# A change to a kernel

A Trainium2 kernel in raw Bass. Each change is traced through the code before it is run; then its result is given, and at the end why.

## The inputs

From the reference program:

~~~python
kernel_name = 'mk_conv_preact_d4_conv_nchw32_r2_b2d618'
~~~

The reference program's inputs, by name, type and shape:

~~~text
x: float32 [4, 32, 256, 256]
L0_conv_weight: float32 [32, 32, 3, 3]
L0_conv_bias: float32 [32]
L1_conv_weights1: float32 [32, 32, 32, 32]
L1_conv_weights2: float32 [32, 32, 32, 32]
L2_conv_conv_w: float32 [32, 32]
L2_conv_conv_b: float32 [32]
L3_conv_conv_w: float32 [1152, 201]
L3_conv_bn_gamma: float32 [1152]
L3_conv_bn_beta: float32 [1152]
L3_conv_bn_mean: float32 [1152]
L3_conv_bn_var: float32 [1152]
~~~

## The kernel

This version passes the check below. Parts that the changes do not touch are left out, as marked.

~~~python
from contextlib import ExitStack
import concourse.bass as bass
from concourse import mybir
ALU = mybir.AluOpType
ACT = mybir.ActivationFunctionType
AX = mybir.AxisListType
F32 = mybir.dt.float32
BF16 = mybir.dt.bfloat16
F32R = mybir.dt.float32r
ds = bass.ds
B, C, H, W = 4, 32, 256, 256
P = 128
HO, WO = H // 2, W // 2
PW = WO + 2
IMG_N = (HO + 2) * PW
MODES = 32
RT = 4
NT = HO // RT
TILE = RT * WO
NPOOL = 5
KW = 52
TAPS3 = 9
FEAT = C * 3
EPS = 1e-5
NCH, CR = 8, 16
CN = CR * WO
L1PE = NT + 8 + 2
NPAIR = NT // 2
RP = 2 * RT
STRIP = (RP + 2) * PW
ARENA = 24064
LINKS = 152
WR_DONE = (1, 0, 4, 6, 2, 3, 5, 7)
WR_DVE = (1, 4, 6)
MIX_ROWS = 20
MAXV = 127.0
MAGIC = 12582912.0
MAX_ROWS = [(0, 0), (0, 2), (2, 0), (2, 2), (1, 0), (1, 2), (0, 1), (2, 1), (1, 1)]
CST = {}
# ... lines 40 to 44 left out
CST_N = _n
def shifts(radius, m, n):
    found = [(d, 2 * d + m - n + radius) for d in (-1, 0, 1)]
    found = [(d, k) for d, k in found if 0 <= k <= 2 * radius]
    return found[0][0], found[0][1], len(found)
def pool_windows(parity):
    return [(i * H // NPOOL - parity + 1) // 2 for i in range(NPOOL)]
def build(nc, x, w0, b0, w2, b2, mixw, w3a, w3b, bn, cst, out):
    with ExitStack() as ctx:
        def sb(name, n, dt=F32):
            return ctx.enter_context(nc.sbuf_tensor(name, [P, n], dt))
        def sem(name):
            return ctx.enter_context(nc.semaphore(name))
# ... lines 58 to 60 left out
        img = sb("img", IMG_N)
        consts = sb("consts", CST_N)
        w0q = sb("w0q", 288, BF16)
        taps0 = sb("taps0", 9 * P, BF16)
        w2r = sb("w2r", P)
        w3h = [sb(f"w3h{k}", 9 * P, F32R) for k in range(2)]
        w3l = [sb(f"w3l{k}", 9 * P, F32R) for k in range(2)]
        bnst = sb("bnst", NT * 6)
        small = sb("small", 160)
        psum = ctx.enter_context(nc.psum_tensor("psum", [P, 8, 512], F32))
        SMALL_BANK = 6
        gn_dram = nc.dram_tensor("gn_dram", (P, IMG_N), F32, kind="Internal").ap()
        mx_dram = nc.dram_tensor("mx_dram", (TAPS3, HO * WO), F32, kind="Internal").ap()
        grid = img[:, :].rearrange("p (r w) -> p r w", w=PW)
        def rows(r, n, c=1, w=WO):
            return grid[:, ds(r, n), c:c + w]
        def tile4(ap):
            return ap.rearrange("p (r w) -> p r w", w=WO)
        def cs(name, p0=0, p1=P):
            return consts[p0:p1, CST[name][0]:CST[name][1]]
        def wk(off, n, p0=0, p1=P):
            return work[p0:p1, off:off + n]
        used = [0]
        def col(n=1):
            used[0] += n
            assert used[0] <= 160
            return small[:, used[0] - n:used[0]]
# ... lines 88 to 95 left out
        zero = sb("zero", 64)
        def wkr(off, n):
            return workr[:, off:off + n]
        xa = [wk(4096 * k, 4096) for k in range(2)]
        junk = [wk(8192 + 2048 * k, 2048).bitcast(BF16) for k in range(2)]
        bnrow = [wk(1152 * k, 1152) for k in range(8)]
        zrow = wk(9216, 1152)
        w3_raw = [wk(12288 + 1152 * k, 1152) for k in range(2)]
        w0f = wk(14592, 288)
        q16 = work[:, 0:IMG_N // 2].bitcast(BF16)
        qgrid = q16.rearrange("p (r w) -> p r w", w=PW)
        ybuf = [wk(8450 + 2048 * k, 2048) for k in range(2)]
# ... lines 108 to 132 left out
        s2_t = wk(11700, 2 * 8 * PW)
        f1_t = wk(13784, 2 * TILE)
        f2_t = wk(14808, 2 * TILE)
        feath = [[wkr(15832 + TILE * (4 * k + f), TILE) for f in range(2)] for k in range(2)]
        featl = [[wkr(15832 + TILE * (4 * k + 2 + f), TILE) for f in range(2)] for k in range(2)]
        pd_t = [wk(19928 + 512 * k, 512) for k in range(6)]
        acc_t = [wk(23000 + 512 * k, 512) for k in range(2)]
        mxt = wk(19928, 512)
        mz = wk(20440, 512)
        s_const, s_fill = sem("s_const"), sem("s_fill")
        s_xa = [sem(f"s_xa{k}") for k in range(2)]
        s_minmax, s_sums = sem("s_minmax"), sem("s_sums")
        s_mom0, s_mom0ps, s_var0, s_root0 = sem("s_mom0"), sem("s_mom0ps"), sem("s_var0"), sem("s_root0")
        s_amax, s_amaxps, s_adiag, s_adps = sem("s_amax"), sem("s_amaxps"), sem("s_adiag"), sem("s_adps")
        s_bnrow, s_bnvar, s_bnroot, s_w3, s_biasrow = (sem("s_bnrow"), sem("s_bnvar"), sem("s_bnroot"),
                                                       sem("s_w3"), sem("s_biasrow"))
# ... lines 149 to 162 left out
        s_gn3, s_gnd = sem("s_gn3"), sem("s_gnd")
        s_mxp, s_mxr, s_mxz, s_mxd = sem("s_mxp"), sem("s_mxr"), sem("s_mxz"), sem("s_mxd")
        s_striph, s_stripl, s_ones = sem("s_striph"), sem("s_stripl"), sem("s_ones")
        s_inr = [sem(f"s_inr{k}") for k in range(2)]
        s_ins, s_inm, s_half, s_fmax, s_hi, s_lo, s_two = (sem("s_ins"), sem("s_inm"), sem("s_half"), sem("s_fmax"),
                                                           sem("s_hi"), sem("s_lo"), sem("s_two"))
        s_y3, s_pd, s_acc = sem("s_y3"), sem("s_pd"), sem("s_acc")
        s_out = [sem(f"s_out{k}") for k in range(2)]
        s_held, s_res, s_ident = sem("s_held"), sem("s_res"), sem("s_ident")
        def hold(eng, s, value):
            eng.wait_ge(s, value)
            eng.sem_inc(s_held, 1)
        V, A, G, T = nc.vector, nc.scalar, nc.gpsimd, nc.tensor
        sbk = psum[:, SMALL_BANK, :]
        class Chain:
            def __init__(self, eng, s, base):
                self.eng, self.s, self.base, self.n = eng, s, base, 0
            def __call__(self, ins):
                self.n += 1
                ins.then_inc(self.s, 1)
                self.eng.wait_ge(self.s, self.base + self.n)
        block = ctx.enter_context(nc.Block())
        @block.sync
        def _(sp):
            for dst, src in ((consts[:, :], cst), (w0f, w0), (b0c, b0), (w2r[:, :], w2), (b2c, b2),
                             (w3_raw[0][0:FEAT + TAPS3, :], w3a), (w3_raw[1][0:FEAT, :], w3b)):
                sp.dma_start(dst, src).then_inc(s_const, 16)
            chunks = x.rearrange("b p (i n) -> p b i n", n=4096)
            sp.sem_inc(s_minmax, 2)
# ... lines 192 to 201 left out
            sp.wait_ge(s_zero, 1)
            sp.dma_start(mx_dram.rearrange("a n -> (a n)").rearrange("(p n) -> p n", p=P), zrow).then_inc(s_mx0, 16)
            sp.wait_ge(s_w3, 1)
            sp.dma_start(w3_raw[0][105:106, :], bnrow[5][96:97, :]).then_inc(s_biasrow, 16)
            sp.wait_ge(s_biasrow, 16)
            sp.wait_ge(s_mx0, 16)
            with sp.Fori(0, B) as b:
                for e in range(NCH):
                    sp.wait_ge(s_res, b * NT + (4 * e + 4))
                    sp.dma_start(rows(1 + CR * e, CR),
                                 x[b, :, CN * e:CN * (e + 1)].rearrange("p (r w) -> p r w", w=WO)
                                 ).then_inc(s_x[e], 16)
                for k in range(2):
                    hold(sp, s_out[k], b * (8 * NT) + 1)
                for k in range(8):
                    if k == 2:
                        hold(sp, s_l1pe, b * L1PE + (NT + 8))
                    if k == 4:
# ... lines 220 to 226 left out
                    for d in range(2):
                        sp.dma_start(mixed2[64 * s:64 * s + 64, 512 * d:512 * d + 512],
                                     mixed[64 * d:64 * d + 64, :]).then_inc(s_dup, 16)
                for e in range(NCH):
                    sp.wait_ge(s_gn3, b * NCH + (e + 1))
                    r0 = 0 if e == 0 else 1 + CR * e
                    r1 = HO + 2 if e == NCH - 1 else 1 + CR * (e + 1)
                    sp.dma_start(gn_dram[:, r0 * PW:r1 * PW], img[:, r0 * PW:r1 * PW]).then_inc(s_gnd, 16)
                byq = gn_dram.rearrange("(q c) n -> c q n", q=4)
                def load_rows(u8):
                    for jj in range(3):
                        m2, off = (0, 1) if jj == 1 else (1, jj // 2)
                        sp.dma_start(
                            s1_t[32 * jj:32 * jj + 32, :].rearrange("p (q n) -> p q n", q=2)[:, :, 0:9 * PW - 2],
                            byq[:, 2 * m2:2 * m2 + 2, ds(u8 * PW + off, 9 * PW - 2)]).then_inc(s_ins, 16)
                    for i in range(3):
                        m1, off = (0, PW) if i == 1 else (1, PW * (i // 2))
                        sp.dma_start(
                            s2_t[32 * i:32 * i + 32, :].rearrange("p (q n) -> p q n", q=2),
                            byq[:, m1:m1 + 3:2, ds(u8 * PW + off, 8 * PW)]).then_inc(s_ins, 16)
                def load_pixels(u8, k):
                    for n in range(4):
                        sp.dma_start(r_t[k][32 * n:32 * n + 32, :].rearrange("p (q n) -> p q n", q=4),
                                     byq[:, :, ds(u8 * PW, 9 * PW)]).then_inc(s_inr[k], 16)
                def load_maxima(u8):
                    sp.dma_start(f1_t[FEAT:FEAT + TAPS3, :], mx_dram[:, ds(u8 * WO, RP * WO)]).then_inc(s_inm, 16)
                def load_next(j, p):
                    u8 = j * (2 * RP) + RP * (p + 1)
                    hold(sp, s_fmax, b * NT + j * 4 + (2 * p + 2))
                    load_rows(u8)
                    hold(sp, s_pd, b * (9 * NT) + j * 36 + (18 * p + 18))
                    load_pixels(u8, (p + 1) % 2)
                    hold(sp, s_hi, b * (2 * NT) + j * 8 + (4 * p + 4))
                    hold(sp, s_lo, b * (2 * NT) + j * 8 + (4 * p + 4))
                    load_maxima(u8)
                hold(sp, s_gnd, b * (16 * NCH) + 16 * NCH)
                load_rows(0)
                load_pixels(0, 0)
                sp.wait_ge(s_mxz, b + 1)
                for n, (i, jj) in enumerate(MAX_ROWS):
                    q, r0, c0 = 2 * (jj != 1) + (i != 1), int(i == 0), int(jj == 0)
                    sp.dma_start(mx_dram[n].rearrange("(r w) -> r w", w=WO)[r0:HO, c0:WO],
                                 mz[0:HO - r0, q * WO:q * WO + WO - c0]).then_inc(s_mxd, 16)
                hold(sp, s_mxd, b * (16 * TAPS3) + 16 * TAPS3)
                sp.wait_ge(s_ones, b + 1)
                load_maxima(0)
                with sp.Fori(0, NPAIR // 2 - 1) as j:
                    load_next(j, 0)
                    load_next(j, 1)
# ... lines 276 to 279 left out
        def _(pe):
            def bank(n):
                return psum[:, n, :]
            def image_row(r):
                return img[:, r * PW + 1:r * PW + 1 + WO]
            pe.sem_inc(s_t0, 2)
            pe.wait_ge(s_const, 16 * 7)
            pe.wait_ge(s_mom0, 1)
            T.matmul(sbk[:, 0:8], cs("group"), st8, start=True, stop=True).then_inc(s_mom0ps, 1)
            pe.wait_ge(s_amax, 1)
            T.transpose(sbk[0:2, 128:256], amax2, cs("ident")).then_inc(s_amaxps, 1)
            pe.wait_ge(s_adiag, 1)
            T.matmul(sbk[:, 256:258], ones_row[0:2, :], adiag[0:2, :], start=True, stop=True).then_inc(s_adps, 1)
            pe.wait_ge(s_biasrow, 16)
            def group_stats(b, g):
                pe.wait_ge(s_gnin, b * 3 + (g + 1))
                T.matmul(sbk[:, 0:2], cs("group"), mv, start=True, stop=True).then_inc(s_gnps, 1)
            with pe.Fori(0, B) as b:
                with pe.Fori(0, NCH) as e:
                    for v in range(4):
                        if v == 0:
                            pe.wait_ge(s_q, b * (NCH + 1) + e + 1)
                        if v == 3:
                            pe.wait_ge(s_q, b * (NCH + 1) + e + 2)
                        pe.wait_ge(s_t0, b * NT + e * 4 + (v + 1))
                        for s in range(9):
                            mm = T.matmul(bank(v % 2), taps0[:, P * s:P * s + P],
                                          qgrid[:, ds(e * CR + (v * RT + s // 3), RT), s % 3:s % 3 + WO],
                                          start=(s == 0), stop=(s == 8))
                        mm.then_inc(s_conv0, 1)
                group_stats(b, 0)
                pe.wait_ge(s_x1, b * NT + (NT + 2))
                for g in range(NT):
                    if g >= 4:
                        pe.wait_ge((s_l1act, s_l1dve)[g % 2], b * 20 + (g // 2 - 1))
                    for r in range(RT):
                        mm = T.transpose(bank(2 + g % 4)[:, P * r:P * r + P], image_row(RT * g + r + 1), cs("ident"))
                    mm.then_inc(s_l1pe, 1)
                dw = cs("dftw").rearrange("p (m f) -> p m f", m=2)
                for g in range(8):
# ... lines 320 to 325 left out
                    for c in range(8):
                        for m2 in range(2):
                            at = (64 * m2 + 32 * m1 + c0 + c) * HO
                            mm = T.matmul(bank(2 + g % 4)[:, 64 * c:64 * c + 64], xt[:, at:at + HO], dw[:, m2, :],
                                          start=(m2 == 0), stop=(m2 == 1))
                    mm.then_inc(s_l1pe, 1)
                pe.wait_ge(s_row, b + 1)
                T.matmul(sbk[:, 64:96], lrow[0:C, 0:128], cs("ident", 0, C)[:, 0:C], start=True, stop=True)
# ... lines 334 to 375 left out
                with pe.Fori(0, NT // 4) as j:
                    for v in range(4):
# ... lines 378 to 382 left out
                        for s in range(9):
                            r0, c0 = (v % 2) * RT + s // 3, s % 3
                            for n, (wt, img_part) in enumerate(((taps2h, hi), (taps2h, lo), (taps2l, hi))):
                                mm = T.matmul(bank(2 + v), wt[:, P * s:P * s + P],
                                              img_part[:, r0:r0 + RT, c0:c0 + WO],
                                              start=(s + n == 0), stop=(s + n == 10))
                        mm.then_inc(s_conv2, 1)
                group_stats(b, 2)
                for g in range(NT):
                    if g % 4 == 0:
                        pe.wait_ge(s_gn3, b * NCH + (g // 4 + 1))
                    if g >= 2:
                        pe.wait_ge(s_mxr, b * NT + (g - 1))
                    for r in range(RT):
                        mm = T.transpose(bank(4 + g % 2)[:, P * r:P * r + P], image_row(RT * g + r + 1), cs("ident"))
                    mm.then_inc(s_mxp, 1)
                pe.wait_ge(s_mxr, b * NT + NT)
                for q in range(4):
                    mm = T.transpose(bank(4)[:, P * q:P * q + P], mxt[:, P * q:P * q + P], cs("ident"))
                mm.then_inc(s_mxp, 1)
                with pe.Fori(0, NT // 2) as j:
                    for k in range(2):
                        pe.wait_ge(s_hi, b * (2 * NT) + j * 4 + (2 * k + 2))
                        pe.wait_ge(s_lo, b * (2 * NT) + j * 4 + (2 * k + 2))
                        for n in range(9):
                            m = 9 * k + n
                            pe.wait_ge(s_pd, b * (9 * NT) + j * 18 + (m + 13))
                            for f, kr in ((0, FEAT + TAPS3 + 1), (1, FEAT)):
                                for i, (wt, ft) in enumerate(((w3h, feath), (w3h, featl), (w3l, feath))):
                                    mm = T.matmul(bank(m % 6), wt[f][0:kr, P * n:P * n + P], ft[k][f][0:kr, :],
                                                  start=(f + i == 0), stop=(f + i == 3))
                            mm.then_inc(s_y3, 1)
        @block.scalar
        def _(act):
            act.sem_inc(s_ident, 1)
            act.sem_inc(s_res, NT)
            with act.Fori(0, B) as b:
                for i in range(4):
                    act.wait_ge(s_xa[i % 2], b * 32 + (16 * (i // 2) + 16))
                    act.wait_ge(s_ident, b * 4 + (i + 1))
                    A.activation(junk[0], xa[i % 2], ACT.Identity, accum_out=sm[:, ds(b * 4 + i, 1)]).then_inc(s_ident, 1)
                    act.wait_ge(s_sums, b * 4 + (i + 2))
                    A.activation(junk[1], xa[i % 2], ACT.Square, accum_out=sq[:, ds(b * 4 + i, 1)]).then_inc(s_sums, 1)
            act.wait_ge(s_var0, 1)
            A.activation(sd0, ve0, ACT.Sqrt).then_inc(s_root0, 1)
            act.wait_ge(s_bnvar, 1)
            A.activation(bnrow[4], bnrow[3], ACT.Sqrt).then_inc(s_bnroot, 1)
            def root(b, g):
                act.wait_ge(s_ve, b * 3 + (g + 1))
                A.activation(sd, ve, ACT.Sqrt).then_inc(s_sd, 1)
            with act.Fori(0, B) as b:
# ... lines 434 to 454 left out
                def clear(r0, r1, half):
                    p0 = 64 * half
                    A.copy(gsp[p0:p0 + 64, r0:r1, 64 - p0:128 - p0],
                           zero[p0:p0 + 64, :].unsqueeze(1).to_broadcast([64, r1 - r0, 64])).then_inc(s_gz, 1)
# ... lines 459 to 465 left out
                for g in range(16):
                    act.wait_ge(s_inv, b * 16 + (g + 1))
                    A.copy(gsp[0:64, :, 0:64].rearrange("p r (m o) -> p o m r", m=2)[:, 2 * g:2 * g + 2, :, :],
                           psum[0:64, 2 + g % 4, :].rearrange("p (o m r) -> p o m r", o=2, m=2)).then_inc(s_inva, 1)
                root(b, 1)
                act.wait_ge(s_fsp, b + 1)
                for h in range(2):
                    A.copy(fbc[:, 400 * h:400 * h + 400], psum[:, 4 + h, 0:400]).then_inc(s_fbc, 1)
                def strip_high(r, k):
                    A.copy(striph[k], img[:, ds(r * PW, STRIP)]).then_inc(s_striph, 1)
                strip_high(0, 0)
                strip_high(RP, 1)
# ... lines 478 to 483 left out
                for e in range(NCH):
                    A.activation(rows(1 + CR * e, CR), rows(1 + CR * e, CR), ACT.Identity, bias=nmr, scale=rstd
                                 ).then_inc(s_gn3, 1)
                act.wait_ge(s_mxp, b * (NT + 1) + (NT + 1))
                A.copy(mz, psum[:, 4, :]).then_inc(s_mxz, 1)
                def high(j, k, free=True):
                    if free:
                        act.wait_ge(s_y3, b * (9 * NT) + j * 18 + (9 * k - 9))
                    for f, (src, kr) in enumerate(((f1_t, FEAT + TAPS3 + 1), (f2_t, FEAT))):
                        act.wait_ge(s_fmax, b * NT + j * 2 + (f + 1))
                        if f == 0:
                            act.wait_ge(s_inm, b * (16 * NPAIR) + j * 16 + 16)
                        A.copy(feath[k][f][0:kr, :], src[0:kr, TILE * k:TILE * k + TILE]).then_inc(s_hi, 1)
                def restore(j, k):
                    act.wait_ge(s_out[k], b * (8 * NT) + j * 16 + 1)
                    A.activation(tile4(acc_t[k]), rows(j * (2 * RT) + (k * RT + 1), RT),
                                 ACT.Identity, bias=mom[:, 0:1], scale=std).then_inc(s_res, 1)
                def store(j, k):
                    act.wait_ge(s_acc, b * (8 * NT) + j * 16 + (8 * k + 16))
                    act.dma_start(out[b, :, ds(j * (2 * TILE) + k * TILE, TILE)], acc_t[k]).then_inc(s_out[k], 16)
                for k in range(2):
                    high(0, k, free=False)
# ... lines 506 to 514 left out
        def _(pool):
            pool.sem_inc(s_acc, 8)
            pool.sem_inc(s_out[0], 1)
            pool.sem_inc(s_out[1], 1)
            G.memset(ones_row[:, :], 1.0).then_inc(s_fill, 1)
            G.memset(zero[:, :], 0.0).then_inc(s_fill, 1)
            G.memset(taps0[:, :], 0.0).then_inc(s_fill, 1)
            G.memset(img[:, :], 0.0).then_inc(s_fill, 1)
            pool.wait_ge(s_minmax, 2 + 16)
            pool.wait_ge(s_sums, 2 + 16)
            G.memset(zrow, 0.0).then_inc(s_zero, 1)
            with pool.Fori(0, B) as b:
                hold(pool, s_spec, b + 1)
                with pool.Fori(0, 2) as j:
                    for k in range(8):
                        if k not in WR_DVE:
                            pool.wait_ge(s_w[k], b * 32 + j * 16 + 16)
                            G.tensor_tensor(wr[k], wr[k], spec, ALU.mult).then_inc(s_prod, 1)
                with pool.Fori(0, NT // 2) as j:
                    for k in range(2):
                        for n in range(1, 9):
                            if n == 1:
                                pool.wait_ge(s_two, b * NT + j * 2 + (k + 1))
                                pool.wait_ge(s_res, b * NT + j * 2 + (NT + k + 1))
                            else:
                                pool.wait_ge(s_pd, b * (9 * NT) + j * 18 + (9 * k + n + 19))
                                pool.wait_ge(s_acc, b * (8 * NT) + j * 16 + (8 * k + n + 7))
                            G.tensor_tensor(acc_t[k], acc_t[k], pd_t[(9 * k + n) % 6], ALU.add).then_inc(s_acc, 1)
        @block.vector
        def _(v):
# ... lines 545 to 548 left out
            with v.Fori(0, B) as b:
                for i in range(4):
                    v.wait_ge(s_xa[i % 2], b * 32 + (16 * (i // 2) + 16))
                    V.tensor_reduce(mx[:, ds(b * 4 + i, 1)], xa[i % 2], AX.X, ALU.max)
                    V.tensor_reduce(mn[:, ds(b * 4 + i, 1)], xa[i % 2], AX.X, ALU.min).then_inc(s_minmax, 1)
            v.wait_ge(s_minmax, 2 + 16)
            v.wait_ge(s_sums, 2 + 16)
            v.wait_ge(s_const, 16 * 7)
            v.wait_ge(s_fill, 4)
            def by_batch(ap):
                return ap.rearrange("p (b i) -> p b i", i=4)
            def rsqrt(link, r, var, root, t):
                link(V.reciprocal(r, root))
                link(V.tensor_tensor(t, r, r, ALU.mult))
                link(V.tensor_tensor(t, t, var, ALU.mult))
                link(V.tensor_scalar(t, t, -0.5, 1.5, ALU.mult, ALU.add))
                link(V.tensor_tensor(r, r, t, ALU.mult))
# ... lines 566 to 568 left out
            pre(V.tensor_reduce(st8[:, 4:8], by_batch(sq), AX.X, ALU.add))
            V.tensor_scalar(st8, st8, 1.0 / (HO * WO), None, ALU.mult).then_inc(s_mom0, 1)
            v.wait_ge(s_mom0ps, 1)
            pre(V.tensor_copy(mu0, sbk[:, 0:4]))
            pre(V.tensor_tensor(ve0, mu0, mu0, ALU.mult))
            pre(V.tensor_tensor(ve0, sbk[:, 4:8], ve0, ALU.subtract))
            V.tensor_scalar(ve0, ve0, 0.0, EPS, ALU.max, ALU.add).then_inc(s_var0, 1)
            v.wait_ge(s_root0, 1)
            rsqrt(pre, rs0, ve0, sd0, a0)
# ... lines 578 to 585 left out
            V.tensor_scalar(adiag[0:2, :], cs("ident", 0, 2)[:, 0:2], tmp1[0:2, :], None, ALU.mult).then_inc(s_adiag, 1)
# ... lines 587 to 598 left out
            def place_taps(taps, radius, one):
                ts = taps.rearrange("p (dy dx n o) -> p dy dx n o", dy=3, dx=3, n=4)
                for m2 in range(2):
                    for m1 in range(2):
                        for n2 in range(2):
                            for n1 in range(2):
                                dy, ky, ny = shifts(radius, m1, n1)
                                dx, kx, nx = shifts(radius, m2, n2)
                                p0 = 64 * m2 + 32 * m1
                                last = one(ts[p0:p0 + 32, dy + 1:dy + 1 + ny, dx + 1:dx + 1 + nx, 2 * n2 + n1, :],
                                           p0, ky, ny, kx, nx)
                return last
# ... lines 611 to 623 left out
            V.scalar_tensor_tensor(out=bnrow[5], in0=bnrow[1], scalar=1.0 / TAPS3, in1=bnrow[7],
                                   op0=ALU.mult, op1=ALU.subtract).then_inc(s_w3, 1)
            v.wait_ge(s_biasrow, 16)
            for f, kr in ((0, n + 1), (1, FEAT)):
                pre(V.tensor_copy(w3h[f][0:kr, :], w3_raw[f][0:kr, :]))
                pre(V.tensor_tensor(w3l[f][0:kr, :], w3_raw[f][0:kr, :], w3h[f][0:kr, :].bitcast(F32), ALU.subtract))
            v.wait_ge(s_mx0, 16)
            with v.Fori(0, B) as b:
                link = Chain(v, s_link, b * LINKS)
                def group_norm(g):
                    link(V.bn_aggr(mv, bnst[:, :]))
                    link(V.tensor_tensor(tmp1, mv[:, 0:1], mv[:, 0:1], ALU.mult))
                    V.tensor_tensor(mv[:, 1:2], mv[:, 1:2], tmp1, ALU.add).then_inc(s_gnin, 1)
                    v.wait_ge(s_gnps, b * 3 + (g + 1))
                    link(V.tensor_copy(mom, sbk[:, 0:2]))
                    link(V.tensor_tensor(tmp1, mom[:, 0:1], mom[:, 0:1], ALU.mult))
                    link(V.tensor_tensor(ve, mom[:, 1:2], tmp1, ALU.subtract))
                    V.tensor_scalar(ve, ve, 0.0, EPS, ALU.max, ALU.add).then_inc(s_ve, 1)
                    v.wait_ge(s_sd, b * 3 + (g + 1))
                    rsqrt(link, rstd, ve, sd, tmp1)
                def stats(r, t):
                    link_n = bnst[:, ds(t * 6, 6)] if not isinstance(t, int) else bnst[:, 6 * t:6 * t + 6]
                    return V.bn_stats(link_n, rows(r, RT))
                V.tensor_copy(ab[:, 0:1], a0[:, ds(b, 1)])
                V.tensor_copy(ab[:, 1:2], o0[:, ds(b, 1)]).then_inc(s_ab, 1)
                V.memset(qgrid[:, 0:HO + 2:HO + 1, :], 0.0)
                V.memset(qgrid[:, 1:HO + 1, 0:PW:PW - 1], 0.0)
# ... lines 651 to 785 left out
                def strip_low(r, k, u):
                    v.wait_ge(s_striph, b * (NT // 2) + u + 1)
                    V.tensor_tensor(stripl[k], img[:, ds(r * PW, STRIP)], striph[k].bitcast(F32), ALU.subtract
                                    ).then_inc(s_stripl, 1)
# ... lines 790 to 809 left out
                link(V.tensor_tensor(nmr, mom[:, 0:1], rstd, ALU.mult))
                V.tensor_scalar(nmr, nmr, -1.0, None, ALU.mult).then_inc(s_rstd, 1)
                mx_rq = mxt.rearrange("p (q r) -> p r q", q=4)
                with v.Fori(0, NT // 2) as j:
                    for k in range(2):
                        v.wait_ge(s_mxp, b * (NT + 1) + j * 2 + (k + 1))
                        V.tensor_reduce(mx_rq[:, ds(j * (2 * RT) + k * RT, RT), :],
                                        psum[:, 4 + k, :].rearrange("p (r q c) -> p r q c", r=RT, q=4), AX.X, ALU.max
                                        ).then_inc(s_mxr, 1)
                V.memset(f1_t[96:128, :], 1.0).then_inc(s_ones, 1)
                s1 = s1_t.rearrange("p (m r w) -> p m r w", m=2, w=PW)
                s2 = s2_t.rearrange("p (m r w) -> p m r w", m=2, w=PW)
                f1, f2 = tile4(f1_t[0:FEAT, :]), tile4(f2_t[0:FEAT, :])
                def maxima(j, p, step):
                    base = b * NT + j * 4 + 2 * p
                    if step == 0:
                        v.wait_ge(s_ins, b * (96 * NPAIR) + j * 192 + (96 * p + 96))
                        V.tensor_tensor(f1, s1[0:FEAT, 1, 0:RP, 0:WO], s1[0:FEAT, 0, 1:RP + 1, 0:WO], ALU.max
                                        ).then_inc(s_half, 1)
                    if step == 1:
                        V.tensor_tensor(f2, s2[0:FEAT, 1, :, 0:WO], s2[0:FEAT, 0, :, 1:WO + 1], ALU.max
                                        ).then_inc(s_half, 1)
                    if step == 2:
                        v.wait_ge(s_half, base + 1)
                        V.tensor_tensor(f1, f1, s1[0:FEAT, 1, 1:RP + 1, 0:WO], ALU.max).then_inc(s_fmax, 1)
                    if step == 3:
                        v.wait_ge(s_half, base + 2)
                        V.tensor_tensor(f2, f2, s2[0:FEAT, 1, :, 1:WO + 1], ALU.max).then_inc(s_fmax, 1)
                def low(j, p, k, f):
                    kr = (FEAT + TAPS3 + 1, FEAT)[f]
                    v.wait_ge(s_hi, b * (2 * NT) + j * 8 + (4 * p + 2 * k + f + 1))
                    V.tensor_tensor(featl[k][f][0:kr, :], (f1_t, f2_t)[f][0:kr, TILE * k:TILE * k + TILE],
                                    feath[k][f][0:kr, :].bitcast(F32), ALU.subtract).then_inc(s_lo, 1)
                def pair(j, p, more=True):
                    rv = r_t[p].rearrange("p (q r w) -> p q r w", q=4, w=PW)
                    v.wait_ge(s_inr[p], b * (32 * NPAIR) + j * 64 + 64)
                    for m in range(18):
                        k, n = divmod(m, 9)
                        i, jj = divmod(n, 3)
                        q, y0, x0 = 2 * (jj != 1) + (i != 1), int(i > 0) + RT * k, int(jj > 0)
                        v.wait_ge(s_y3, b * (9 * NT) + j * 36 + (18 * p + m + 1))
                        k6, n6 = divmod(m - 6, 9)
                        if n6 == 0:
                            v.wait_ge(s_two, b * NT + j * 4 + (2 * p + k6 + 1))
                        else:
                            v.wait_ge(s_acc, b * (8 * NT) + j * 32 + (16 * p + 8 * k6 + n6 + 8))
                        V.scalar_tensor_tensor(
                            out=tile4(pd_t[m % 6]), in0=tile4(psum[:, m % 6, :]), scalar=0.0,
                            in1=rv[:, q, y0:y0 + RT, x0:x0 + WO], op0=ALU.max, op1=ALU.mult).then_inc(s_pd, 1)
                        if n == 2:
                            v.wait_ge(s_pd, b * (9 * NT) + j * 36 + (18 * p + 9 * k + 20))
                            two = pd_t[(9 * k + 1) % 6]
                            V.tensor_tensor(two, pd_t[(9 * k) % 6], two, ALU.add).then_inc(s_two, 1)
                        if m in (0, 1):
                            low(j, p, 1, m)
                        if more and m in (3, 4, 5, 6):
                            if m == 3:
                                v.wait_ge(s_lo, b * (2 * NT) + j * 8 + (4 * p + 4))
                            maxima(j, p + 1, m - 3)
                        if more and m in (10, 12):
                            low(j, p + 1, 0, m // 2 - 5)
                for step in range(4):
                    maxima(0, 0, step)
                for f in range(2):
                    low(0, 0, 0, f)
                with v.Fori(0, NPAIR // 2 - 1) as j:
# ... lines 876 to 881 left out
def _tables():
    import numpy as np
    t = np.zeros((P, CST_N), np.float64)
    def put(name, a):
        t[0:a.shape[0], CST[name][0]:CST[name][1]] = a
# ... lines 887 to 902 left out
    put("phase", np.concatenate([np.tile(even, (64, 1)), np.tile(odd, (64, 1))]))
# ... lines 904 to 906 left out
    put("idftw", np.tile(np.concatenate([np.cos(a), np.sin(a)]), (2, 1)))
# ... lines 908 to 931 left out
def kernel(x, L0_conv_weight, L0_conv_bias, L1_conv_weights1, L1_conv_weights2, L2_conv_conv_w, L2_conv_conv_b,
# ... lines 933 to 936 left out
    def tiled(a, n):
        return np.tile(np.asarray(a), n)
    xj = np.asarray(x).reshape(B, C, HO, 2, WO, 2).transpose(0, 5, 3, 1, 2, 4).reshape(B, P, HO * WO)
    w0 = np.tile(np.asarray(L0_conv_weight).transpose(1, 2, 3, 0).reshape(C, 9 * C), (4, 1))
    w2 = np.tile(np.asarray(L2_conv_conv_w).transpose(1, 0), (4, 4))
    b0 = np.tile(np.asarray(L0_conv_bias).reshape(C, 1), (4, 1))
    b2 = np.tile(np.asarray(L2_conv_conv_b).reshape(C, 1), (4, 1))
    mw = np.concatenate([np.asarray(L1_conv_weights1), np.asarray(L1_conv_weights2)], 2)
    mw = mw.reshape(C, 2, 16, 2 * MODES, MODES).transpose(1, 3, 2, 0, 4).reshape(P, 16 * C * MODES)
    def columns(a):
        return a.reshape(a.shape[0], C, TAPS3, 2, 2).transpose(0, 2, 4, 3, 1).reshape(a.shape[0], -1)
# ... lines 948 to 952 left out
    ins = {"x": xj, "w0": w0, "b0": b0, "w2": w2, "b2": b2, "mixw": mw, "w3a": w3[rows_a], "w3b": w3[rows_b],
           "bn": bn, "cst": _tables()}
    nc = bacc.Bacc("TRN2", target_bir_lowering=False, num_devices=1)
    arrays, args = {}, []
    for name, a in ins.items():
        a = np.ascontiguousarray(a)
        arrays[f"in_{name}"] = a
        args.append(nc.dram_tensor(f"in_{name}", a.shape, mybir.dt.from_np(a.dtype), kind="ExternalInput").ap())
    args.append(nc.dram_tensor("out_x", (B, P, HO * WO), F32, kind="ExternalOutput").ap())
# ... lines 962 to 965 left out
~~~

## The check

Each version is built for the chip and then run in the instruction-level simulator with its race detector on. The run must end, and the outputs must be finite and agree with the reference within bounds. A version can fail by a data race, a semaphore race, a deadlock, NaN or inf, wrong values, a read of memory that it has not written, or a refusal by the build. The simulator fills memory that was never written with NaN and refuses most reads of bytes that still belong to an earlier tile.

## Change 1, to the kernel above

~~~diff
--- before.py
+++ after.py
@@ -63,14 +63,13 @@
         w0q = sb("w0q", 288, BF16)
         taps0 = sb("taps0", 9 * P, BF16)
         w2r = sb("w2r", P)
-        w3h = [sb(f"w3h{k}", 9 * P, F32R) for k in range(2)]
-        w3l = [sb(f"w3l{k}", 9 * P, F32R) for k in range(2)]
+        w5 = [sb(f"w5_{n}", 9 * P, F32R) for n in range(5)]
         bnst = sb("bnst", NT * 6)
         small = sb("small", 160)
         psum = ctx.enter_context(nc.psum_tensor("psum", [P, 8, 512], F32))
         SMALL_BANK = 6
         gn_dram = nc.dram_tensor("gn_dram", (P, IMG_N), F32, kind="Internal").ap()
-        mx_dram = nc.dram_tensor("mx_dram", (TAPS3, HO * WO), F32, kind="Internal").ap()
+        mx_dram = nc.dram_tensor("mx_dram", (3 * TAPS3, HO * WO), F32, kind="Internal").ap()
         grid = img[:, :].rearrange("p (r w) -> p r w", w=PW)
         def rows(r, n, c=1, w=WO):
             return grid[:, ds(r, n), c:c + w]
@@ -99,9 +98,11 @@
         xa = [wk(4096 * k, 4096) for k in range(2)]
         junk = [wk(8192 + 2048 * k, 2048).bitcast(BF16) for k in range(2)]
         bnrow = [wk(1152 * k, 1152) for k in range(8)]
-        zrow = wk(9216, 1152)
-        w3_raw = [wk(12288 + 1152 * k, 1152) for k in range(2)]
-        w0f = wk(14592, 288)
+        zrow = wk(9216, 3 * 1152)
+        w3_raw = [wk(16384 + 1152 * k, 1152) for k in range(2)]
+        w0f = wk(18688, 288)
+        w3_hi = [wkr(18976 + 1152 * k, 1152) for k in range(2)]
+        w3_lo = [wkr(21280 + 1152 * k, 1152) for k in range(2)]
         q16 = work[:, 0:IMG_N // 2].bitcast(BF16)
         qgrid = q16.rearrange("p (r w) -> p r w", w=PW)
         ybuf = [wk(8450 + 2048 * k, 2048) for k in range(2)]
@@ -133,12 +134,11 @@
         s2_t = wk(11700, 2 * 8 * PW)
         f1_t = wk(13784, 2 * TILE)
         f2_t = wk(14808, 2 * TILE)
-        feath = [[wkr(15832 + TILE * (4 * k + f), TILE) for f in range(2)] for k in range(2)]
-        featl = [[wkr(15832 + TILE * (4 * k + 2 + f), TILE) for f in range(2)] for k in range(2)]
+        xh, xl, yl, zh = ([wkr(15832 + TILE * (4 * k + n), TILE) for k in range(2)] for n in range(4))
         pd_t = [wk(19928 + 512 * k, 512) for k in range(6)]
         acc_t = [wk(23000 + 512 * k, 512) for k in range(2)]
         mxt = wk(19928, 512)
-        mz = wk(20440, 512)
+        mz = wkr(20440, 3 * 512)
         s_const, s_fill = sem("s_const"), sem("s_fill")
         s_xa = [sem(f"s_xa{k}") for k in range(2)]
         s_minmax, s_sums = sem("s_minmax"), sem("s_sums")
@@ -164,7 +164,9 @@
         s_mxp, s_mxr, s_mxz, s_mxd = sem("s_mxp"), sem("s_mxr"), sem("s_mxz"), sem("s_mxd")
         s_striph, s_stripl, s_ones = sem("s_striph"), sem("s_stripl"), sem("s_ones")
         s_inr = [sem(f"s_inr{k}") for k in range(2)]
-        s_ins, s_inm, s_half, s_fmax, s_hi, s_lo, s_two = (sem("s_ins"), sem("s_inm"), sem("s_half"), sem("s_fmax"),
+        s_odd = [sem(f"s_odd{k}") for k in range(2)]
+        s_w5, s_parts, s_gn0, s_mxl = sem("s_w5"), sem("s_parts"), sem("s_gn0"), sem("s_mxl")
+        s_ins, s_half, s_fmax, s_hi, s_lo, s_two = (sem("s_ins"), sem("s_half"), sem("s_fmax"),
                                                            sem("s_hi"), sem("s_lo"), sem("s_two"))
         s_y3, s_pd, s_acc = sem("s_y3"), sem("s_pd"), sem("s_acc")
         s_out = [sem(f"s_out{k}") for k in range(2)]
@@ -203,8 +205,22 @@
             sp.dma_start(mx_dram.rearrange("a n -> (a n)").rearrange("(p n) -> p n", p=P), zrow).then_inc(s_mx0, 16)
             sp.wait_ge(s_w3, 1)
             sp.dma_start(w3_raw[0][105:106, :], bnrow[5][96:97, :]).then_inc(s_biasrow, 16)
-            sp.wait_ge(s_biasrow, 16)
             sp.wait_ge(s_mx0, 16)
+            def assemble():
+                hi, lo = w3_hi, w3_lo
+                for n, p0, src, r0, r1 in (
+                        (0, 0, hi[0], 0, 96), (0, 96, hi[1], 0, 32),
+                        (1, 0, lo[0], 0, 96), (1, 96, lo[1], 0, 32),
+                        (2, 0, hi[0], 0, 96), (2, 96, lo[1], 32, 64),
+                        (3, 0, hi[1], 0, 96), (3, 96, lo[1], 64, 96),
+                        (4, 32, hi[1], 32, 96),
+                        (4, 96, hi[0], 96, 105), (4, 105, hi[0], 96, 105),
+                        (4, 114, lo[0], 96, 105),
+                        (4, 123, hi[0], 105, 106), (4, 124, lo[0], 105, 106)):
+                    sp.dma_start(w5[n][p0:p0 + r1 - r0, :].bitcast(F32), src[r0:r1, :].bitcast(F32)
+                                 ).then_inc(s_w5, 16)
+            sp.wait_ge(s_parts, 1)
+            assemble()
             with sp.Fori(0, B) as b:
                 for e in range(NCH):
                     sp.wait_ge(s_res, b * NT + (4 * e + 4))
@@ -213,6 +229,7 @@
                                  ).then_inc(s_x[e], 16)
                 for k in range(2):
                     hold(sp, s_out[k], b * (8 * NT) + 1)
+                sp.wait_ge(s_w5, 16 * 14)
                 for k in range(8):
                     if k == 2:
                         hold(sp, s_l1pe, b * L1PE + (NT + 8))
@@ -227,11 +244,6 @@
                     for d in range(2):
                         sp.dma_start(mixed2[64 * s:64 * s + 64, 512 * d:512 * d + 512],
                                      mixed[64 * d:64 * d + 64, :]).then_inc(s_dup, 16)
-                for e in range(NCH):
-                    sp.wait_ge(s_gn3, b * NCH + (e + 1))
-                    r0 = 0 if e == 0 else 1 + CR * e
-                    r1 = HO + 2 if e == NCH - 1 else 1 + CR * (e + 1)
-                    sp.dma_start(gn_dram[:, r0 * PW:r1 * PW], img[:, r0 * PW:r1 * PW]).then_inc(s_gnd, 16)
                 byq = gn_dram.rearrange("(q c) n -> c q n", q=4)
                 def load_rows(u8):
                     for jj in range(3):
@@ -248,28 +260,41 @@
                     for n in range(4):
                         sp.dma_start(r_t[k][32 * n:32 * n + 32, :].rearrange("p (q n) -> p q n", q=4),
                                      byq[:, :, ds(u8 * PW, 9 * PW)]).then_inc(s_inr[k], 16)
-                def load_maxima(u8):
-                    sp.dma_start(f1_t[FEAT:FEAT + TAPS3, :], mx_dram[:, ds(u8 * WO, RP * WO)]).then_inc(s_inm, 16)
+                def load_maxima(t4, k):
+                    sp.dma_start(zh[k][96:96 + 3 * TAPS3, :].bitcast(F32), mx_dram[:, ds(t4 * WO, TILE)]
+                                 ).then_inc(s_odd[k], 16)
                 def load_next(j, p):
                     u8 = j * (2 * RP) + RP * (p + 1)
                     hold(sp, s_fmax, b * NT + j * 4 + (2 * p + 2))
                     load_rows(u8)
                     hold(sp, s_pd, b * (9 * NT) + j * 36 + (18 * p + 18))
                     load_pixels(u8, (p + 1) % 2)
-                    hold(sp, s_hi, b * (2 * NT) + j * 8 + (4 * p + 4))
-                    hold(sp, s_lo, b * (2 * NT) + j * 8 + (4 * p + 4))
-                    load_maxima(u8)
-                hold(sp, s_gnd, b * (16 * NCH) + 16 * NCH)
-                load_rows(0)
+                    for k in range(2):
+                        hold(sp, s_y3, b * (9 * NT) + j * 36 + (18 * p + 9 * k + 9))
+                        load_maxima(u8 + RT * k, k)
+                for e in range(NCH):
+                    sp.wait_ge(s_gn3, b * NCH + (e + 1))
+                    r0 = 0 if e == 0 else 1 + CR * e
+                    r1 = HO + 2 if e == NCH - 1 else 1 + CR * (e + 1)
+                    sp.dma_start(gn_dram[:, r0 * PW:r1 * PW], img[:, r0 * PW:r1 * PW]
+                                 ).then_inc(s_gn0 if e == 0 else s_gnd, 16)
+                    if e == 3:
+                        hold(sp, s_gn0, b * 16 + 16)
+                        load_rows(0)
                 load_pixels(0, 0)
-                sp.wait_ge(s_mxz, b + 1)
+                hold(sp, s_mxz, b * 2 + 2)
+                sp.wait_ge(s_mxl, b + 1)
+                planes = mx_dram.rearrange("(v n) (r w) -> n r v w", n=TAPS3, w=WO)
                 for n, (i, jj) in enumerate(MAX_ROWS):
                     q, r0, c0 = 2 * (jj != 1) + (i != 1), int(i == 0), int(jj == 0)
-                    sp.dma_start(mx_dram[n].rearrange("(r w) -> r w", w=WO)[r0:HO, c0:WO],
-                                 mz[0:HO - r0, q * WO:q * WO + WO - c0]).then_inc(s_mxd, 16)
+                    sp.dma_start(planes[n, r0:HO, :, c0:WO],
+                                 mz.bitcast(F32).rearrange("p (v q w) -> p v q w", v=3, q=4)[0:HO - r0, :, q, 0:WO - c0]
+                                 ).then_inc(s_mxd, 16)
+                hold(sp, s_ones, b * 2 + 2)
                 hold(sp, s_mxd, b * (16 * TAPS3) + 16 * TAPS3)
-                sp.wait_ge(s_ones, b + 1)
-                load_maxima(0)
+                for k in range(2):
+                    load_maxima(RT * k, k)
+                hold(sp, s_gnd, b * (16 * (NCH - 1)) + 16 * (NCH - 1))
                 with sp.Fori(0, NPAIR // 2 - 1) as j:
                     load_next(j, 0)
                     load_next(j, 1)
@@ -309,6 +334,7 @@
                         mm.then_inc(s_conv0, 1)
                 group_stats(b, 0)
                 pe.wait_ge(s_x1, b * NT + (NT + 2))
+                pe.wait_ge(s_w5, 16 * 14)
                 for g in range(NT):
                     if g >= 4:
                         pe.wait_ge((s_l1act, s_l1dve)[g % 2], b * 20 + (g // 2 - 1))
@@ -391,26 +417,26 @@
                 for g in range(NT):
                     if g % 4 == 0:
                         pe.wait_ge(s_gn3, b * NCH + (g // 4 + 1))
-                    if g >= 2:
-                        pe.wait_ge(s_mxr, b * NT + (g - 1))
+                    if g >= 4:
+                        pe.wait_ge(s_mxr, b * NT + (g - 3))
                     for r in range(RT):
-                        mm = T.transpose(bank(4 + g % 2)[:, P * r:P * r + P], image_row(RT * g + r + 1), cs("ident"))
+                        mm = T.transpose(bank(2 + g % 4)[:, P * r:P * r + P], image_row(RT * g + r + 1), cs("ident"))
                     mm.then_inc(s_mxp, 1)
                 pe.wait_ge(s_mxr, b * NT + NT)
                 for q in range(4):
-                    mm = T.transpose(bank(4)[:, P * q:P * q + P], mxt[:, P * q:P * q + P], cs("ident"))
+                    mm = T.transpose(bank(0)[:, P * q:P * q + P], mxt[:, P * q:P * q + P], cs("ident"))
                 mm.then_inc(s_mxp, 1)
                 with pe.Fori(0, NT // 2) as j:
                     for k in range(2):
-                        pe.wait_ge(s_hi, b * (2 * NT) + j * 4 + (2 * k + 2))
+                        pe.wait_ge(s_hi, b * (5 * NT) + j * 10 + (5 * k + 5))
                         pe.wait_ge(s_lo, b * (2 * NT) + j * 4 + (2 * k + 2))
+                        pe.wait_ge(s_odd[k], b * (8 * NT) + j * 16 + 16)
                         for n in range(9):
                             m = 9 * k + n
                             pe.wait_ge(s_pd, b * (9 * NT) + j * 18 + (m + 13))
-                            for f, kr in ((0, FEAT + TAPS3 + 1), (1, FEAT)):
-                                for i, (wt, ft) in enumerate(((w3h, feath), (w3h, featl), (w3l, feath))):
-                                    mm = T.matmul(bank(m % 6), wt[f][0:kr, P * n:P * n + P], ft[k][f][0:kr, :],
-                                                  start=(f + i == 0), stop=(f + i == 3))
+                            for i, (ft, kr) in enumerate(((xh, P), (xh, P), (xl, P), (yl, P), (zh, 125))):
+                                mm = T.matmul(bank(m % 6), w5[i][0:kr, P * n:P * n + P], ft[k][0:kr, :],
+                                              start=(i == 0), stop=(i == 4))
                             mm.then_inc(s_y3, 1)
         @block.scalar
         def _(act):
@@ -485,15 +511,16 @@
                     A.activation(rows(1 + CR * e, CR), rows(1 + CR * e, CR), ACT.Identity, bias=nmr, scale=rstd
                                  ).then_inc(s_gn3, 1)
                 act.wait_ge(s_mxp, b * (NT + 1) + (NT + 1))
-                A.copy(mz, psum[:, 4, :]).then_inc(s_mxz, 1)
+                A.copy(mz[:, 0:512], psum[:, 0, :]).then_inc(s_mxz, 1)
+                A.copy(mz[:, 1024:1536], psum[:, 0, :]).then_inc(s_mxz, 1)
                 def high(j, k, free=True):
                     if free:
                         act.wait_ge(s_y3, b * (9 * NT) + j * 18 + (9 * k - 9))
-                    for f, (src, kr) in enumerate(((f1_t, FEAT + TAPS3 + 1), (f2_t, FEAT))):
-                        act.wait_ge(s_fmax, b * NT + j * 2 + (f + 1))
-                        if f == 0:
-                            act.wait_ge(s_inm, b * (16 * NPAIR) + j * 16 + 16)
-                        A.copy(feath[k][f][0:kr, :], src[0:kr, TILE * k:TILE * k + TILE]).then_inc(s_hi, 1)
+                    act.wait_ge(s_fmax, b * NT + j * 2 + 2)
+                    at = slice(TILE * k, TILE * k + TILE)
+                    for dst, p0, src, r0, r1 in ((xh, 0, f1_t, 0, 96), (zh, 0, f2_t, 0, 96), (xh, 96, f2_t, 0, 32),
+                                                 (xl, 96, f2_t, 32, 64), (yl, 96, f2_t, 64, 96)):
+                        A.copy(dst[k][p0:p0 + r1 - r0, :], src[r0:r1, at]).then_inc(s_hi, 1)
                 def restore(j, k):
                     act.wait_ge(s_out[k], b * (8 * NT) + j * 16 + 1)
                     A.activation(tile4(acc_t[k]), rows(j * (2 * RT) + (k * RT + 1), RT),
@@ -518,6 +545,7 @@
             pool.sem_inc(s_out[1], 1)
             G.memset(ones_row[:, :], 1.0).then_inc(s_fill, 1)
             G.memset(zero[:, :], 0.0).then_inc(s_fill, 1)
+            G.memset(w5[4][0:32, :].bitcast(F32), 0.0).then_inc(s_fill, 1)
             G.memset(taps0[:, :], 0.0).then_inc(s_fill, 1)
             G.memset(img[:, :], 0.0).then_inc(s_fill, 1)
             pool.wait_ge(s_minmax, 2 + 16)
@@ -554,7 +582,7 @@
             v.wait_ge(s_minmax, 2 + 16)
             v.wait_ge(s_sums, 2 + 16)
             v.wait_ge(s_const, 16 * 7)
-            v.wait_ge(s_fill, 4)
+            v.wait_ge(s_fill, 5)
             def by_batch(ap):
                 return ap.rearrange("p (b i) -> p b i", i=4)
             def rsqrt(link, r, var, root, t):
@@ -625,8 +653,10 @@
                                    op0=ALU.mult, op1=ALU.subtract).then_inc(s_w3, 1)
             v.wait_ge(s_biasrow, 16)
             for f, kr in ((0, n + 1), (1, FEAT)):
-                pre(V.tensor_copy(w3h[f][0:kr, :], w3_raw[f][0:kr, :]))
-                pre(V.tensor_tensor(w3l[f][0:kr, :], w3_raw[f][0:kr, :], w3h[f][0:kr, :].bitcast(F32), ALU.subtract))
+                pre(V.tensor_copy(w3_hi[f][0:kr, :], w3_raw[f][0:kr, :]))
+                ins = V.tensor_tensor(w3_lo[f][0:kr, :], w3_raw[f][0:kr, :], w3_hi[f][0:kr, :].bitcast(F32), ALU.subtract)
+            ins.then_inc(s_parts, 1)
+            v.wait_ge(s_parts, 1)
             v.wait_ge(s_mx0, 16)
             with v.Fori(0, B) as b:
                 link = Chain(v, s_link, b * LINKS)
@@ -810,13 +840,14 @@
                 link(V.tensor_tensor(nmr, mom[:, 0:1], rstd, ALU.mult))
                 V.tensor_scalar(nmr, nmr, -1.0, None, ALU.mult).then_inc(s_rstd, 1)
                 mx_rq = mxt.rearrange("p (q r) -> p r q", q=4)
-                with v.Fori(0, NT // 2) as j:
-                    for k in range(2):
-                        v.wait_ge(s_mxp, b * (NT + 1) + j * 2 + (k + 1))
-                        V.tensor_reduce(mx_rq[:, ds(j * (2 * RT) + k * RT, RT), :],
-                                        psum[:, 4 + k, :].rearrange("p (r q c) -> p r q c", r=RT, q=4), AX.X, ALU.max
+                with v.Fori(0, NT // 4) as j:
+                    for k in range(4):
+                        v.wait_ge(s_mxp, b * (NT + 1) + j * 4 + (k + 1))
+                        V.tensor_reduce(mx_rq[:, ds(j * (4 * RT) + k * RT, RT), :],
+                                        psum[:, 2 + k, :].rearrange("p (r q c) -> p r q c", r=RT, q=4), AX.X, ALU.max
                                         ).then_inc(s_mxr, 1)
-                V.memset(f1_t[96:128, :], 1.0).then_inc(s_ones, 1)
+                for k in range(2):
+                    V.memset(zh[k][96:128, :].bitcast(F32), 1.0).then_inc(s_ones, 1)
                 s1 = s1_t.rearrange("p (m r w) -> p m r w", m=2, w=PW)
                 s2 = s2_t.rearrange("p (m r w) -> p m r w", m=2, w=PW)
                 f1, f2 = tile4(f1_t[0:FEAT, :]), tile4(f2_t[0:FEAT, :])
@@ -836,10 +867,10 @@
                         v.wait_ge(s_half, base + 2)
                         V.tensor_tensor(f2, f2, s2[0:FEAT, 1, :, 1:WO + 1], ALU.max).then_inc(s_fmax, 1)
                 def low(j, p, k, f):
-                    kr = (FEAT + TAPS3 + 1, FEAT)[f]
-                    v.wait_ge(s_hi, b * (2 * NT) + j * 8 + (4 * p + 2 * k + f + 1))
-                    V.tensor_tensor(featl[k][f][0:kr, :], (f1_t, f2_t)[f][0:kr, TILE * k:TILE * k + TILE],
-                                    feath[k][f][0:kr, :].bitcast(F32), ALU.subtract).then_inc(s_lo, 1)
+                    low_, high_, src = ((xl, xh, f1_t), (yl, zh, f2_t))[f]
+                    v.wait_ge(s_hi, b * (5 * NT) + j * 20 + (10 * p + 5 * k + f + 1))
+                    V.tensor_tensor(low_[k][0:FEAT, :], src[0:FEAT, TILE * k:TILE * k + TILE],
+                                    high_[k][0:FEAT, :].bitcast(F32), ALU.subtract).then_inc(s_lo, 1)
                 def pair(j, p, more=True):
                     rv = r_t[p].rearrange("p (q r w) -> p q r w", q=4, w=PW)
                     v.wait_ge(s_inr[p], b * (32 * NPAIR) + j * 64 + 64)
@@ -865,11 +896,17 @@
                         if more and m in (3, 4, 5, 6):
                             if m == 3:
                                 v.wait_ge(s_lo, b * (2 * NT) + j * 8 + (4 * p + 4))
+                                v.wait_ge(s_hi, b * (5 * NT) + j * 20 + (10 * p + 10))
                             maxima(j, p + 1, m - 3)
                         if more and m in (10, 12):
                             low(j, p + 1, 0, m // 2 - 5)
-                for step in range(4):
-                    maxima(0, 0, step)
+                maxima(0, 0, 0)
+                maxima(0, 0, 1)
+                v.wait_ge(s_mxz, b * 2 + 2)
+                V.tensor_tensor(mz[:, 512:1024], psum[:, 0, :], mz[:, 0:512].bitcast(F32), ALU.subtract
+                                ).then_inc(s_mxl, 1)
+                maxima(0, 0, 2)
+                maxima(0, 0, 3)
                 for f in range(2):
                     low(0, 0, 0, f)
                 with v.Fori(0, NPAIR // 2 - 1) as j:
~~~

### Trace

1. Diff hunks in order.
 - `w3h`/`w3l` (4 tiles) become `w5` (5 tiles); `mx_dram` grows from 9 to 27 rows.
 - `zrow` grows, `w3_raw` and `w0f` move; `w3_hi`, `w3_lo` are new arena views.
 - `feath`/`featl` become `xh, xl, yl, zh`; `mz` is 1536 wide.
 - Semaphores: `s_odd[k]`, `s_w5`, `s_parts`, `s_gn0`, `s_mxl` added; `s_inm` dropped.
 - SP: `assemble()` (14 DMAs), `load_maxima` into `zh[96:123]`, `load_rows(0)` after e=3, 3-plane scatter.
 - PE: `s_w5` wait, transposes on banks 2..5 and then 0, five matmuls per tap.
 - ACT: two `mz` copies, five copies per `high`.
 - Pool: memset of `w5[4][0:32]`. DVE: weight split, reduce over four banks, `zh` memsets, `low`, `mz` low part.

2. Setup arena, in words. `bnrow` ends at 9216; `zrow` 9216..12672; `w3_raw` 16384..18688; `w0f` ..18976; `w3_hi` ..21280; `w3_lo` ..23584, below 24064. `junk` covers 8192..12288 and overlaps `zrow`, but Pool waits `s_minmax` and `s_sums` at 18 first. 27·16384/128 = 3456 = 3·1152, so the zero DMA matches its source.

3. SBUF space: the tiles grow by one of 4608 bytes. Declarations at lines 58 to 60 and 88 to 95 and `CST_N` are not printed, so the total cannot be formed.

4. Are the weights complete before assembly? In the split loop only the last `tensor_tensor` increments `s_parts`. VectorE is strict FIFO by the Trainium skill, and the f=1 `pre` wait also sits behind f=0's subtraction. The bias row is loaded under `s_biasrow`, which DVE still awaits before reading `w3_raw`; SP's removed wait is covered by `s_parts`. The chain count of `pre` falls, but it is counted in the object itself.

5. `w5` coverage. Tiles 0 to 3 fill 96+32 = 128 rows. Tile 4: rows 0:32 by Pool memset, 32:96, 96:105, 105:114, 114:123, 123, 124 by DMA, which equals the 125 rows read. The list has 14 entries, so `16 * 14` is the full count. The memset reaches PE through `s_fill` 5 → DVE → `s_parts` → SP → `s_w5`; there are now five Pool memsets.

6. Can batch work overwrite `w3_hi`/`w3_lo` (18976..23584) while the DMAs read them? Printed early writers are `qgrid` (0..8450) and `ybuf` (8450..12546). PE waits `s_w5` before the L1 transposes, and SP waits it before the `s_w` loads. Some L1 buffer offsets and ACT's clear are left out; the printed writers are clear of it.

7. Algebra. Write F2 in thirds a, b, c. `w5[0]`, `w5[1]` with `xh`: hi and lo weights times high F1 and high a. `w5[2]` with `xl`: hi·low F1 and lo·high b. `w5[3]` with `yl`: hi·low F2 and lo·high c. `w5[4]` with `zh`: zero·a, hi·high b and c, then hi·maxHigh, hi·maxLow, lo·maxHigh, and the bias hi and lo times 1. Every product of the old three-term split appears once.

8. Partition legality: ACT copies at 0, 32, 64 into 96, each 32 wide, or 96 rows at 0. DVE `low` has both inputs at partition 0. The DVE `mz` subtraction has one PSUM input. DMAs touch only SBUF and DRAM, with F32 on both sides, so no cast is asked of HWDGE. One F32R question remains: the page does not state a rule on DMA-written F32R operands. The Trainium skill does say that a float32r destination would cast, which the bitcasts avoid; the bytes had already been written as F32R.

9. Max planes. Is `mz` ready? ACT's copies to 0:512 and 1024:1536 raise `s_mxz` by 2 per batch; DVE waits `b*2+2`, writes 512:1024, raises `s_mxl`; SP waits both. The views are r × 3 × w on both sides. `mz` spans 20440..21976, beyond `mxt` (19928..20440), under `pd_t[1..3]`. First write of a `pd_t` follows `s_y3`, which follows PE's `s_odd[0]` wait, issued after SP held `s_mxd`. Closed by that chain.

10. PSUM. Transpose g=4 reuses bank 2 and waits `s_mxr` ≥ 1, the reduce of g=0; g=31 waits 28, tile 27. DVE waits `j*4+k+1`, 1 to 32. Bank 0 then takes `mxt`; ACT reads, and DVE reads after both ACT copies. The first y3 matmul into bank 0 waits `s_odd[0]`, behind `s_mxl`. No same-bank overlap.

11. Early `load_rows(0)`. `s_gn0` covers chunk 0, rows 0..16; the loads need rows 0..9. `load_pixels(0,0)` needs rows 0..8, also in chunk 0. Later rows wait for `s_gnd` at 112 per batch, seven DMAs. Conv2 must have finished before `gn3` is issued, so its strips are no longer read.

12. `s_odd` counts. Two initial loads, then one per k in each later pair: 16 per k per batch, 256 = 8·NT. PE waits 16, 32, … 256. The refill for k waits `s_y3` at 9 or 18 of the present pair, so PE has finished that `zh[k]`. Rows 123..127 keep the memset's 1.0, because `high` writes `zh` only in 0:96 and the DMA stops at 123. `s_ones` is held at two per batch before the first load.

13. `s_hi` counts. Five per tile, 160 per batch = 5·NT. `low` for k=1 waits 6 and 7, after `xh` and `zh` high parts; PE waits 5 then 10. Rewriting F1 at m=3 waits both `s_lo` 4 and `s_hi` 10, covering the extra ACT reads of `f2_t`. `high` for tile t waits y3 ≥ 9(t−1), so tile t−2 has released its buffers.

14. Could it deadlock? DVE at the `mz` wait needs ACT after 33 `s_mxp`, which needs 32 `s_mxr`, already issued. `s_ins` needs only gn3 and `s_gn0`. At m=3 DVE waits `s_hi` 10 of its pair; tile 1's `high` needs only the previous pair's tiles. In `load_next`, rows and pixels precede the y3 holds, so DVE's next maxima are not blocked. No cycle is found.

15. Removed waits: `s_inm` is replaced by `s_odd`; its printed users are gone. The riskiest access is the refill of `zh[96:123]`, closed by `hold(sp, s_y3, ... + 9 * k + 9)`. Residual risk lies in the unprinted space total, L1 layout and any F32R build check. Forecast: the version passes.

Verdict before the run: it passes the check (chance of passing: 76 in 100).

### Result

The version passed the check.

## Why change 1 passed

A near version failed with a data race:

~~~text
PsumBankConflict: PSUM bank conflict (core 0): DVE READ(psum) and the earlier Activation READ(psum) both use PSUM bank 0, partitions 0-31, and nothing orders them: the earlier instruction is Activation instruction #145 and engine DVE is only synchronized with Activation instructions through #144.
Prior Instruction I-2446 : ACT TensorCopy out=[dt.float32r@workr_49_set+21464:[[24064, 128], [1, 512]]] in=[dt.float32@psum_set:[[4096, 128], [1, 512]]]  update:S[s_mxz]++1
[cut]
~~~

From that version to this one:

~~~diff
--- before.py
+++ after.py
@@ -283,5 +283,5 @@
                         load_rows(0)
                 load_pixels(0, 0)
-                sp.wait_ge(s_mxz, b * 2 + 2)
+                hold(sp, s_mxz, b * 2 + 2)
                 sp.wait_ge(s_mxl, b + 1)
                 planes = mx_dram.rearrange("(v n) (r w) -> n r v w", n=TAPS3, w=WO)
@@ -903,5 +903,5 @@
                 maxima(0, 0, 0)
                 maxima(0, 0, 1)
-                v.wait_ge(s_mxz, b * 2 + 1)
+                v.wait_ge(s_mxz, b * 2 + 2)
                 V.tensor_tensor(mz[:, 512:1024], psum[:, 0, :], mz[:, 0:512].bitcast(F32), ALU.subtract
                                 ).then_inc(s_mxl, 1)
~~~

The easiest place to break is PSUM bank 0. The final maxima transposes fill it, and two engines then read it. ACT issues two copies, `A.copy(mz[:, 0:512], psum[:, 0, :])` and `A.copy(mz[:, 1024:1536], psum[:, 0, :])`, each adding 1 to `s_mxz`. DVE then subtracts with `psum[:, 0, :]` as an input. `v.wait_ge(s_mxz, b * 2 + 2)` puts that read after both copies.

The near version waited for `b * 2 + 1`, which only the first copy must satisfy. Its message names I-2446, the ACT copy whose output starts at 21464 = 20440 + 1024, so the second copy. DVE was synchronized only through #144, so nothing ordered its read after #145, which also reads bank 0. The first copy's result, which DVE needs as data, was ready; nothing made sure that the bank was free.

The rule that reads by two engines conflict comes from the message. The Trainium skill agrees: VectorE and ScalarE reads of one bank and quadrant raise a collision on trn2. The near version itself is not run on a chip. The version pair also turns SP's `s_mxz` wait into `hold`; the message does not concern that line, and its separate effect is not run.

PE's next write of bank 0 stays behind `s_mxl` through SP's loads and `s_odd[0]`.

The trace in hindsight. The forecast was right. Step 10 decided it: "DVE reads after both ACT copies" is the very order the near version lacked, though step 15 named the `zh` refill as riskiest.

Step 11 is false in "the loads need rows 0..9": the patterns end within 9·130 elements, so rows 0..8. Step 5 is false in "there are now five Pool memsets": six are printed, five of them raising `s_fill`.

Steps 3 and 6 rested on left-out lines, as did step 11's conv2 order and step 12's last load of each batch. The result settles, for the build and simulator, that the space fits and that the F32R operands are accepted.

To carry over. When a change adds a second reader of a PSUM bank and quadrant on another engine, check that its waits cover every earlier access by other engines to that bank and quadrant, not just the one whose data it needs.
